# A change to a kernel

A Trainium2 kernel in raw Bass. Each change is traced through the code before it is run; then its result is given, and at the end why.

## The inputs

From the reference program:

~~~python
kernel_name = 'mk_adj_ffn_d1_adj_r2_1a37ab'
_drawn_inputs = setup_inputs
def setup_inputs(seed: int=0):
    np.random.seed(seed)
    _w = jnp.asarray
    def _rec_inputs():
        import jax
        import jax.numpy as jnp
        _gk = jax.random.key(seed)
        x = -0.0002422 + 1 * jax.random.normal(jax.random.fold_in(_gk, 1), (128, 128, 128), jnp.float32)
        _a = jax.random.bernoulli(jax.random.fold_in(_gk, 2), 0.125, (128, 128, 128))
        _a = jnp.logical_or(_a, jnp.swapaxes(_a, -1, -2))
        _a = jnp.logical_or(_a, jnp.eye(128, dtype=bool))
        adj = _a.astype(jnp.int32)
        return (x, adj)
    x, adj = _rec_inputs()
    def _L0_gnn_setup():
        import jax, jax.numpy as jnp
        import numpy as np
        NEG_INF = -9000000000000000.0
        LEAKY_SLOPE = 0.2
        key = jax.random.key(seed)
        k1, k2, k3, k4, k5, k6 = jax.random.split(key, 6)
        B, N, D = (256, 200, 128)
        hidden = jax.random.normal(k1, (B, N, D), dtype=jnp.float32)
        adj = jax.random.randint(k2, (B, N, N), 0, 5, dtype=jnp.int32)
        a0 = jax.random.normal(k3, (D,), dtype=jnp.float32)
        a1 = jax.random.normal(k4, (D,), dtype=jnp.float32)
        a2 = jax.random.normal(k5, (D,), dtype=jnp.float32)
        a3 = jax.random.normal(k6, (D,), dtype=jnp.float32)
        return {'hidden': hidden, 'adj': adj, 'a0': a0, 'a1': a1, 'a2': a2, 'a3': a3}
    _L0_gnn_all = _L0_gnn_setup()
    _L0_gnn_in = {k: v for k, v in _L0_gnn_all.items() if k in ('a0', 'a1', 'a2', 'a3')}
    del _L0_gnn_all
    def _L0_ffn_setup():
        import jax, jax.numpy as jnp
        import numpy as np
        D_MODEL = 128
        N_EXPERTS = 16
        HIDDEN = 256
        SCALE = 0.02
        key = jax.random.key(seed)
        ks = jax.random.split(key, 5)
        x = jax.random.normal(ks[0], (4, 4096, D_MODEL), dtype=jnp.float32)
        gate_w = jax.random.normal(ks[1], (D_MODEL, N_EXPERTS), dtype=jnp.float32) * SCALE
        gate_b = jnp.zeros((N_EXPERTS,), dtype=jnp.float32)
        w1 = jax.random.normal(ks[2], (N_EXPERTS, D_MODEL, HIDDEN), dtype=jnp.float32) * SCALE
        w2 = jax.random.normal(ks[3], (N_EXPERTS, D_MODEL, HIDDEN), dtype=jnp.float32) * SCALE
        w3 = jax.random.normal(ks[4], (N_EXPERTS, HIDDEN, D_MODEL), dtype=jnp.float32) * SCALE
        return {'x': x, 'gate_w': gate_w, 'gate_b': gate_b, 'w1': w1, 'w2': w2, 'w3': w3}
    _L0_ffn_all = _L0_ffn_setup()
    _L0_ffn_in = {k: v for k, v in _L0_ffn_all.items() if k in ('gate_w', 'gate_b', 'w1', 'w2', 'w3')}
    del _L0_ffn_all
    return {'x': x, 'adj': adj, 'L0_gnn_a0': _L0_gnn_in['a0'], 'L0_gnn_a1': _L0_gnn_in['a1'], 'L0_gnn_a2': _L0_gnn_in['a2'], 'L0_gnn_a3': _L0_gnn_in['a3'], 'L0_ffn_gate_w': _L0_ffn_in['gate_w'], 'L0_ffn_gate_b': _L0_ffn_in['gate_b'], 'L0_ffn_w1': _L0_ffn_in['w1'], 'L0_ffn_w2': _L0_ffn_in['w2'], 'L0_ffn_w3': _L0_ffn_in['w3']}
def setup_inputs(seed=0):
    import zlib
    import numpy as np
    out = dict(_drawn_inputs(seed))
    spreads = {'L0_ffn_gate_b': (0.0, 0.8)}
    factors = {'L0_ffn_gate_w': 8.0, 'L0_ffn_w1': 8.0, 'L0_ffn_w2': 8.0, 'L0_ffn_w3': 8.0}
    for name, (base, spread) in spreads.items():
        noise = np.random.default_rng([zlib.crc32(name.encode()), seed]).standard_normal(out[name].shape)
        drawn = base * np.exp(spread * noise) if base else spread * noise
        out[name] = jnp.asarray(drawn.astype(out[name].dtype))
    for name, factor in factors.items():
        out[name] = (out[name] * factor).astype(out[name].dtype)
    return out
~~~

## The kernel

This version passes the check below. Parts that the changes do not touch are left out, as marked.

~~~python
import concourse.bass as bass
from concourse import mybir
from contextlib import ExitStack
def gnn_then_moe(nc: bass.Bass, x, adj, a0, a1, a2, a3, gate_w, gate_b, w1, w2, w3, out):
    f32, bf16, i32, u32, u16 = (mybir.dt.float32, mybir.dt.bfloat16, mybir.dt.int32, mybir.dt.uint32,
                                mybir.dt.uint16)
    ALU, ACT, AX = mybir.AluOpType, mybir.ActivationFunctionType, mybir.AxisListType.X
    ds = bass.ds
    P = 128
    B, N, D = x.shape
    E, _, H = w1.shape
    K = 4
    T = 4
    G = B // T
    C = T * D
    TOP = 2
    EPS = 1e-5
    SLOPE = 0.2
    NEG_INF = -9e15
    TOKENS = B * N
    HC = H // P
    ROW = D + 4
    GATE, DEST = D, D + 1
    W2 = 2 * P
    EW = 2 * H + HC * D
    REGION = TOKENS + W2
    IDLE = E * REGION
    TILES = TOP * TOKENS // W2 + E
    NOWHERE = 2 * TOP * TOKENS
    HB, SB, XQ = 3, 3, 4
    dispatched = nc.dram_tensor("dispatched", (IDLE + W2, ROW), f32, kind="Internal").ap()
    results = nc.dram_tensor("results", (TOKENS * TOP, D), f32, kind="Internal").ap()
# ... lines 33 to 37 left out
    with ctx:
        def sb(name, shape, dt=f32):
            return ctx.enter_context(nc.sbuf_tensor(name, shape, dt))
        def pb(name, shape, dt=f32):
            return ctx.enter_context(nc.psum_tensor(name, shape, dt))
        def sem(name):
            return ctx.enter_context(nc.semaphore(name))
        X = sb("X", [P, B * D])
        wts = sb("wts", [P, E * EW])
        ident = sb("ident", [P, P])
        S = 8
# ... lines 49 to 54 left out
        stats1 = sb("stats1", [P, T, 6])
        stats2 = sb("stats2", [P, T, 6])
        mv = sb("mv", [P, 2, 2, T, 2])
        veps = sb("veps", [P, 2, 2, T])
        rstd = sb("rstd", [P, 2, 2, T])
        shift = sb("shift", [P, 2, 2, T])
        minus_half = sb("minus_half", [P, 2, T])
# ... lines 62 to 69 left out
        x2T = sb("x2T", [P, C])
        gwt = sb("gwt", [P, E])
# ... lines 72 to 76 left out
        ebase = sb("ebase", [P, E])
        onehot = sb("onehot", [P, 2, TOP, T * E])
        taken = sb("taken", [P, T * E], bf16)
        takensum = sb("takensum", [P, E])
        before = sb("before", [P, E], bf16)
        pos = sb("pos", [P, T * E])
        hit = sb("hit", [P, TOP, T * E])
        slot = sb("slot", [P, SB, TOP * T], i32)
        gap = sb("gap", [P, 2, T])
        e2 = sb("e2", [P, 2, T])
        den = sb("den", [P, T])
# ... lines 88 to 108 left out
        TURNS = 4
# ... lines 110 to 115 left out
        ZS = 4
        zin = late[:, 0:ZS * T * TOP * D].rearrange("p (u c) -> p u c", u=ZS)
        bank = [pb(f"bank{i}", [P, 512]) for i in range(4)]
        psS = pb("psS", [P, T, K * D])
        psT, psE, psO, psL = bank
# ... lines 121 to 132 left out
        s_st1 = sem("s_st1")
        s_ag1 = sem("s_ag1")
        s_ve = sem("s_ve")
        s_rs = sem("s_rs")
        s_sh = sem("s_sh")
        s_h = sem("s_h")
        s_hTp = sem("s_hTp")
        s_hT = sem("s_hT")
# ... lines 141 to 149 left out
        s_probT = sem("s_probT")
        s_O = sem("s_O")
        s_rinv = sem("s_rinv")
        s_x1 = sem("s_x1")
        s_st2 = sem("s_st2")
        s_ag2 = sem("s_ag2")
        s_x2 = sem("s_x2")
        s_x2Tp = sem("s_x2Tp")
        s_x2T = sem("s_x2T")
        s_L = sem("s_L")
# ... lines 160 to 164 left out
        s_cum = sem("s_cum")
        s_tsum = sem("s_tsum")
        s_before = sem("s_before")
        s_pos = sem("s_pos")
        s_hit = sem("s_hit")
        s_gap = sem("s_gap")
        s_e2 = sem("s_e2")
        s_den = sem("s_den")
        s_g1 = sem("s_g1")
        s_g2 = sem("s_g2")
        s_rows = sem("s_rows")
        s_scat = [sem(f"s_scat{i}") for i in range(SB)]
# ... lines 177 to 197 left out
        CONSTS = 11
        def stage_row(p, t, r):
            at = (t * TOP + r) * ROW
            return stage[:, p, at:at + ROW]
        def stage_v(p):
            return stage[:, p, :].rearrange("p (t r c) -> p t r c", t=T, r=TOP)
        def wait(eng, s, value):
            if not isinstance(value, int) or value > 0:
                eng.wait_ge(s, value)
        def wait_apart(eng, *waits):
            waits = [(s, v if isinstance(v, int) else eng.snap(v)) for s, v in waits]
            eng.wait_ge(s_const, CONSTS)
            for s, value in waits:
                wait(eng, s, value)
        LAST_LAG = 5
        def steps(body):
            for s in range(G + LAST_LAG):
                body(s, lambda lag: 0 <= s - lag < G)
        def norms(s):
            return slice(0 if s < G else 1, 2 if 0 <= s - 3 < G else 1)
        def tiles(eng, body, ahead):
            def fixed(j):
                body(j // S, j % S, lambda d: 0 <= j + d < TILES)
            for j in range(-ahead, S):
                fixed(j)
            with eng.Fori(1, TILES // S - 1) as n:
                for u in range(S):
                    body(n, u, lambda d: True)
            for j in range(TILES - S, TILES + 1):
                fixed(j)
        def done(eng, sems, n, u, d):
            wait(eng, sems[(u + d) % TURNS], n * (S // TURNS) + (u + d) // TURNS + 1)
# ... lines 230 to 232 left out
            def load_x(g):
                wait(sp, s_x[g % XQ], g // XQ * 16)
                sp.dma_start(X[:, ds(g * C, C)].rearrange("p (t d) -> p t d", t=T),
                             x_v[:, ds(g * T, T), :]).then_inc(s_x[g % XQ], 16)
            def load_adj(g):
                wait(sp, s_mask, g - 1)
                sp.dma_start(adjt[:, g % 2, :].rearrange("p (t d) -> p t d", t=T),
                             adj_v[:, ds(g * T, T), :]).then_inc(s_adj[g % 2], 16)
            def load_expert(e):
                sp.dma_start(wts[:, ds(e * EW, H)], w1[ds(e, 1), :, :].rearrange("e d h -> d (e h)")
                             ).then_inc(s_w, 16)
                sp.dma_start(wts[:, ds(e * EW + H, H)], w2[ds(e, 1), :, :].rearrange("e d h -> d (e h)")
                             ).then_inc(s_w, 16)
                sp.dma_start(wts[:, ds(e * EW + 2 * H, HC * D)].rearrange("p (c o) -> p c o", c=HC),
                             w3[ds(e, 1), :, :].rearrange("e (c p) o -> p (e c) o", p=P)).then_inc(s_w, 16)
# ... lines 248 to 272 left out
            def load_tile(j, u, n):
                wait(sp, s_z[u], n * 32)
                sp.sem_inc(s_turn, 1)
                row = sp.value_load(trow_i[0:1, ds(j, 1)], min_val=0, max_val=IDLE)
                sp.dma_start(xin[:, u, :, :], dispatched[ds(row, W2), :].rearrange("(k p) c -> p k c", p=P)
                             ).then_inc(s_in[u], 16)
                e = sp.value_load(texp_i[0:1, ds(j, 1)], min_val=0, max_val=E - 1)
                sp.dma_start(we[:, u, :], wts[:, ds(e * EW, EW)]).then_inc(s_we[u], 16)
# ... lines 281 to 287 left out
            def load_results(g, u, n):
                if not isinstance(n, int) or n > 0:
                    sp.wait_ge(s_sum, g - ZS + 1)
                sp.dma_start(zin[:, u, :].rearrange("p (t c) -> p t c", t=T),
                             results_v[:, ds(g * T, T), :]).then_inc(s_zin[u], 16)
# ... lines 293 to 298 left out
        def _(pool):
# ... lines 300 to 315 left out
            nc.gpsimd.affine_select(out=lower[:, :], in_=ones[:, :], compare_op=ALU.is_gt, fill=0.0,
                                    base=0, pattern=[[1, P]], channel_multiplier=-1).then_inc(s_const, 1)
            nc.gpsimd.memset(padding[:, :, DEST:DEST + 1].bitcast(i32), NOWHERE).then_inc(s_pad, 1)
            pool.wait_ge(s_const, 9)
            nc.gpsimd.tensor_scalar(ebase[:, :], eiota[:, :], float(REGION), None, ALU.mult).then_inc(s_const, 1)
            nc.gpsimd.memset(takensum[:, :], 0.0).then_inc(s_const, 1)
            def step(s, on):
                if s < G + 3:
                    ln = norms(s)
                    pool.wait_ge(s_ve, s + 1)
                    wait(pool, s_sh, s - 1)
                    nc.gpsimd.tensor_tensor(rstd[:, s % 2, ln, :], veps[:, s % 2, ln, :], minus_half[:, ln, :],
                                            ALU.pow).then_inc(s_rs, 1)
                if on(5):
                    g = s - 5
                    pool.wait_ge(s_rows, g + 1)
                    for r in range(TOP):
                        for t in range(T):
                            at = r * T + t
                            pool.indirect_dma_start(
                                dispatched[:, :], bass.IndirectOffsetOnAxis(ap=slot[:, g % SB, at:at + 1], axis=0),
                                stage_row(g % SB, t, r), None).then_inc(s_scat[g % SB], 16)
            steps(step)
            def tile_out(n, u, on):
                if on(-1):
                    done(pool, s_y, n, u, -1)
                    pool.sem_inc(s_turn2, 1)
                    u = (u - 1) % S
                    for k in range(2):
                        pool.indirect_dma_start(
                            results[:, :],
                            bass.IndirectOffsetOnAxis(ap=xin[:, u, k, DEST:DEST + 1].bitcast(i32), axis=0),
                            y[:, u, k, :], None, bounds_check=TOKENS * TOP - 1, oob_is_err=False
                        ).then_inc(s_z[u], 16)
            tiles(pool, tile_out, 0)
        @block.scalar
        def _(act):
            act.wait_ge(s_small, 6 * 16)
            act.wait_ge(s_const, CONSTS)
            def step(s, on):
                b = (s - 1) % 2
                if on(1):
                    g = s - 1
                    act.wait_ge(s_sh, s)
                    wait(act, s_O, g - HB + 1)
                    for t in range(T):
                        last = nc.scalar.activation(h[:, g % HB, t * D:(t + 1) * D], X[:, ds(g * C + t * D, D)],
                                                    ACT.Identity, scale=rstd[:, b, 0, t:t + 1],
                                                    bias=shift[:, b, 0, t:t + 1])
                    last.then_inc(s_h, 1)
                if on(4):
                    g = s - 4
                    act.wait_ge(s_sh, s)
                    wait(act, s_scat[g % SB], g // SB * (T * TOP * 16))
                    for t in range(T):
                        last = nc.scalar.activation(
                            stage_v(g % SB)[:, t, 0, 0:D], X[:, ds(g * C + t * D, D)], ACT.Identity,
                            scale=rstd[:, b, 1, t:t + 1], bias=shift[:, b, 1, t:t + 1])
                    last.then_inc(s_x2, 1)
                if on(1):
                    g = s - 1
                    act.wait_ge(s_hTp, g + 1)
                    wait(act, s_S, g)
                    nc.scalar.activation(hT[:, :], psT[:, :], ACT.Copy)
                if on(4):
                    g = s - 4
                    act.wait_ge(s_x2Tp, g + 1)
                    wait(act, s_L, g)
                    nc.scalar.activation(x2T[:, :], psE[:, :], ACT.Copy).then_inc(s_x2T, 1)
                if on(1):
                    for k in range(K):
                        last = nc.scalar.activation(hTa[:, k, :], psT[:, :], ACT.Copy, scale=acol[:, k:k + 1])
                    last.then_inc(s_hT, 1)
                if on(2):
                    g, p = s - 2, s % 2
                    act.wait_ge(s_nm, g + 1)
                    wait(act, s_rinv, g - 1)
                    for t in range(T):
                        c = slice(t * D, (t + 1) * D)
                        last = nc.scalar.activation(prob[:, p, c], prob[:, p, c], ACT.Exp,
                                                    bias=negmax[:, p, t:t + 1],
                                                    accum_out=rowsum[:, p, t:t + 1])
                    last.then_inc(s_prob, 1)
                    act.wait_ge(s_probTp, g + 1)
                    wait(act, s_O, g)
                    nc.scalar.activation(probT[:, :], psE[:, :], ACT.Copy).then_inc(s_probT, 1)
                if on(4):
                    g = s - 4
                    act.wait_ge(s_gap, g + 1)
                    wait(act, s_g2, g - 1)
                    nc.scalar.activation(e2[:, g % 2, :], gap[:, g % 2, :], ACT.Exp).then_inc(s_e2, 1)
            steps(step)
            def tile(n, u, on):
                w = u % 2
                if on(0):
                    done(act, s_hid, n, u, -2)
                    done(act, s_G, n, u, 0)
                    nc.scalar.activation(silu[:, w, :], psG[w], ACT.Silu).then_inc(s_silu[u % TURNS], 1)
                if on(1):
                    done(act, s_U, n, u, -1)
                    done(act, s_xTp, n, u, 1)
                    nc.scalar.activation(xT[:, 1 - w, :], psX[1 - w][:, 0:W2], ACT.Copy
                                         ).then_inc(s_xT[(u + 1) % TURNS], 1)
            tiles(act, tile, 1)
            def store(g):
                act.wait_ge(s_sum, g + 1)
                act.dma_start(out_v[:, ds(g * T, T), :],
                              X[:, ds(g * C, C)].rearrange("p (t d) -> p t d", t=T)).then_inc(s_out, 16)
# ... lines 424 to 427 left out
        def _(dve):
# ... lines 429 to 431 left out
            def bc_e(ap, shape):
                return ap.to_broadcast(shape)
            def step(s, on):
                if 0 < s < G + 4:
                    ln, b = norms(s - 1), (s - 1) % 2
                    dve.wait_ge(s_rs, s)
                    wait(dve, s_h, min(s - 2, G))
                    wait(dve, s_x2, s - 5)
                    v.scalar_tensor_tensor(shift[:, b, ln, :], mv[:, b, ln, :, 0], -1.0, rstd[:, b, ln, :],
                                           ALU.mult, ALU.mult).then_inc(s_sh, 1)
                if on(2):
                    g, p = s - 2, s % 2
                    dve.wait_ge(s_mask, g + 1)
                    dve.wait_ge(s_S, g + 1)
                if on(0):
                    dve.wait_ge(s_x[s % XQ], (s // XQ + 1) * 16)
                    wait(dve, s_ag1, s)
                for k in range(K):
                    if on(2):
# ... lines 451 to 454 left out
                        else:
                            dve.wait_ge(s_selk[k - 1], g + 1)
                            v.copy_predicated(sc, mask[:, p, k, :].rearrange("p (t d) -> p t d", t=T), of_k
                                              ).then_inc(s_selk[k] if k < K - 1 else s_sel, 1)
                    if on(0):
                        last = v.bn_stats(stats1[:, k, :], X[:, ds(s * C + k * D, D)])
                if on(0):
                    last.then_inc(s_st1, 1)
                if on(5):
                    g = s - 5
                    dve.wait_ge(s_e2, g + 1)
                    v.tensor_scalar(den[:, :], e2[:, g % 2, :], 1.0, None, ALU.add).then_inc(s_den, 1)
                if on(2):
# ... lines 468 to 470 left out
                    v.scalar_tensor_tensor(prob[:, p, :], score[:, p, :], SLOPE, score[:, p, :],
                                           ALU.mult, ALU.max).then_inc(s_leaky, 1)
                if on(5):
                    g = s - 5
                    dve.wait_ge(s_cum, g + 1)
                    v.tensor_tensor(pos[:, :].rearrange("p (t e) -> p t e", t=T),
                                    psL[:, T * E:2 * T * E].rearrange("p (t e) -> p t e", t=T),
                                    ebase[:, :].unsqueeze(1).to_broadcast([P, T, E]), ALU.add
                                    ).then_inc(s_pos, 1)
                    dve.wait_ge(s_tsum, g + 1)
                    v.tensor_tensor(before[:, :], before[:, :], takensum[:, :], ALU.add).then_inc(s_before, 1)
                if on(2):
                    g, p = s - 2, s % 2
                    dve.wait_ge(s_leaky, g + 1)
                    v.tensor_reduce(negmax[:, p, :], prob[:, p, :].rearrange("p (t d) -> p t d", t=T),
                                    AX, ALU.max, negate=True).then_inc(s_nm, 1)
                if on(5):
                    g = s - 5
                    grp = stage_v(g % SB)
                    dve.wait_ge(s_den, g + 1)
                    v.reciprocal(grp[:, :, 0, GATE], den[:, :]).then_inc(s_g1, 1)
                    dve.wait_ge(s_pos, g + 1)
                    v.tensor_tensor(hit[:, :, :], onehot[:, g % 2, :, :],
                                    pos[:, :].unsqueeze(1).to_broadcast([P, TOP, T * E]), ALU.mult
                                    ).then_inc(s_hit, 1)
                    dve.wait_ge(s_g1, g + 1)
                    v.tensor_tensor(grp[:, :, 1, GATE], e2[:, g % 2, :], grp[:, :, 0, GATE], ALU.mult
                                    ).then_inc(s_g2, 1)
                if on(0):
                    dve.wait_ge(s_st1, s + 1)
                    wait(dve, s_sh, s - 1)
                    for t in range(T):
                        last = v.bn_aggr(mv[:, s % 2, 0, t, :], stats1[:, t, :])
                    last.then_inc(s_ag1, 1)
                if on(5):
                    g = s - 5
                    dve.wait_ge(s_hit, g + 1)
                    wait(dve, s_scat[g % SB], g // SB * (T * TOP * 16))
                    with nc.allow_low_precision(reason="whole numbers under 2 ** 24"):
                        v.tensor_reduce(slot[:, g % SB, :], hit[:, :, :].rearrange("p r (t e) -> p (r t) e", t=T),
                                        AX, ALU.add).then_inc(s_rows, 1)
                if on(3):
                    g, q = s - 3, (s - 3) % 2
                    dve.wait_ge(s_prob, g + 1)
                    v.reciprocal(rinv[:, q, :], rowsum[:, q, :]).then_inc(s_rinv, 1)
                    dve.wait_ge(s_O, g + 1)
                    dve.wait_ge(s_rinv, g + 1)
# ... lines 518 to 522 left out
                    dve.wait_ge(s_x1, g + 1)
                    wait(dve, s_ag2, g)
                    for t in range(T):
                        last = v.bn_stats(stats2[:, t, :], X[:, ds(g * C + t * D, D)])
                    last.then_inc(s_st2, 1)
                if on(1):
                    g, q = s - 1, (s - 1) % 2
                    dve.wait_ge(s_adj[q], (g // 2 + 1) * 16)
                    wait(dve, s_leaky, g - 1)
                    v.tensor_scalar(score[:, q, :], adjt[:, q, :], 1.0, NEG_INF / SLOPE, ALU.not_equal, ALU.mult)
                if on(3):
                    g = s - 3
                    dve.wait_ge(s_st2, g + 1)
                    for t in range(T):
                        last = v.bn_aggr(mv[:, s % 2, 1, t, :], stats2[:, t, :])
                    last.then_inc(s_ag2, 1)
                if on(1):
                    for k in range(1, K):
                        last = v.tensor_scalar(mask[:, q, k, :], adjt[:, q, :], float(k + 1), None, ALU.is_equal)
                        if k == 1 and s < G + 3:
                            ln = norms(s)
                            wait(dve, s_ag1, min(s + 1, G))
                            wait(dve, s_ag2, s - 2)
                            v.tensor_scalar(veps[:, s % 2, ln, :], mv[:, s % 2, ln, :, 1], EPS, None, ALU.add
                                            ).then_inc(s_ve, 1)
                    last.then_inc(s_mask, 1)
                elif s < G + 3:
                    ln = norms(s)
                    wait(dve, s_ag1, min(s + 1, G))
                    wait(dve, s_ag2, s - 2)
                    v.tensor_scalar(veps[:, s % 2, ln, :], mv[:, s % 2, ln, :, 1], EPS, None, ALU.add
                                    ).then_inc(s_ve, 1)
                if on(4):
                    g = s - 4
                    grp = stage_v(g % SB)
                    oh = onehot[:, g % 2, :, :]
                    oh4 = oh.rearrange("p r (t e) -> p r t e", t=T)
                    dve.wait_ge(s_L, g + 1)
                    v.tensor_tensor(logit[:, :, :], psL[:, 0:T * E].rearrange("p (t e) -> p t e", t=T),
                                    gbias[:, :].unsqueeze(1).to_broadcast([P, T, E]), ALU.add
# ... lines 563 to 569 left out
                    v.tensor_copy(stage[:, g % SB, :].bitcast(i32).rearrange("p (t r c) -> p t r c", t=T, r=TOP)
                                  [:, :, :, DEST], dest[:, ds(g * (T * TOP), T * TOP)]
                                  .rearrange("p (t r) -> p t r", t=T))
# ... lines 573 to 575 left out
                    last.then_inc(s_bestix, 1)
                    v.tensor_tensor(gap[:, g % 2, :], best[:, :, 1], best[:, :, 0], ALU.subtract).then_inc(s_gap, 1)
                    dve.wait_ge(s_bestix, g + 1)
                    for r in range(TOP):
# ... lines 580 to 589 left out
            def link(ins):
                links[0] += 1
                ins.then_inc(s_mid, 1)
                dve.wait_ge(s_mid, links[0])
# ... lines 594 to 612 left out
            def tile(n, u, on):
                w = u % 2
                if on(0):
                    done(dve, s_Y, n, u, -2)
                    done(dve, s_U, n, u, 0)
                    done(dve, s_silu, n, u, 0)
                    v.tensor_tensor(hid[:, w, :], silu[:, w, :], psU[w], ALU.mult).then_inc(s_hid[u % TURNS], 1)
                if on(-1):
                    k = (u - 1) % S
                    done(dve, s_Y, n, u, -1)
                    for t in range(2):
                        last = v.tensor_scalar(y[:, k, t, :], psY[1 - w][:, t * D:(t + 1) * D],
                                               xin[:, k, t, GATE:GATE + 1], None, ALU.mult)
                    last.then_inc(s_y[k % TURNS], 1)
            tiles(dve, tile, 0)
            def add_results(g, u, n):
                xs = X[:, ds(g * C, C)].rearrange("p (t d) -> p t d", t=T)
                zs = zin[:, u, :].rearrange("p (t r d) -> p t r d", t=T, r=TOP)
                dve.wait_ge(s_zin[u], (n + 1) * 16)
                v.tensor_tensor(xs, xs, zs[:, :, 0], ALU.add).then_inc(s_add, 1)
                dve.wait_ge(s_add, g + 1)
                v.tensor_tensor(xs, xs, zs[:, :, 1], ALU.add).then_inc(s_sum, 1)
# ... lines 635 to 638 left out
        def _(pe):
            mm = nc.tensor.matmul
            pe.wait_ge(s_const, CONSTS)
            pe.wait_ge(s_small, 6 * 16)
            def step(s, on):
                if on(1):
                    g = s - 1
                    pe.wait_ge(s_h, g + 1)
                    wait(pe, s_hT, g)
                    for t in range(T):
                        last = nc.tensor.transpose(psT[:, t * D:(t + 1) * D], h[:, g % HB, t * D:(t + 1) * D],
                                                   ident[:, :])
                    last.then_inc(s_hTp, 1)
                if on(4):
                    g = s - 4
                    pe.wait_ge(s_x2, g + 1)
                    wait(pe, s_probT, min(s - 2, G))
                    for t in range(T):
                        last = nc.tensor.transpose(psE[:, t * D:(t + 1) * D], stage_v(g % SB)[:, t, 0, 0:D],
                                                   ident[:, :])
                    last.then_inc(s_x2Tp, 1)
                    pe.wait_ge(s_x2T, g + 1)
                    wait(pe, s_pos, g)
                    for t in range(T):
                        last = mm(psL[:, t * E:(t + 1) * E], x2T[:, t * D:(t + 1) * D], gwt[:, :],
                                  start=True, stop=True)
                    last.then_inc(s_L, 1)
                if on(1):
                    g = s - 1
                    pe.wait_ge(s_hT, g + 1)
                    wait(pe, s_sel, g)
                    for t in range(T):
                        last = mm(psS[:, t, :], hT[:, t * D:(t + 1) * D], hTa[:, :, t * D:(t + 1) * D],
                                  start=True, stop=True)
                    last.then_inc(s_S, 1)
                if on(2):
                    g, p = s - 2, s % 2
                    pe.wait_ge(s_prob, g + 1)
                    wait(pe, s_probT, g)
                    wait(pe, s_x2T, s - 3)
                    for t in range(T):
                        last = nc.tensor.transpose(psE[:, t * D:(t + 1) * D], prob[:, p, t * D:(t + 1) * D],
                                                   ident[:, :])
                    last.then_inc(s_probTp, 1)
                    pe.wait_ge(s_probT, g + 1)
                    wait(pe, s_x1, g)
                    for t in range(T):
                        c = slice(t * D, (t + 1) * D)
                        last = mm(psO[:, c], probT[:, c], h[:, g % HB, c], start=True, stop=True)
                    last.then_inc(s_O, 1)
                if on(4):
                    g = s - 4
                    pe.wait_ge(s_taken, g + 1)
                    wait(pe, s_before, g)
                    at = psL[:, T * E:2 * T * E]
                    mm(at, lower[:, :], taken[:, :], start=True, stop=False)
                    for t in range(T - 1):
                        n = T - 1 - t
                        mm(at[:, (t + 1) * E:].rearrange("p (t e) -> p t e", e=E), ones[:, :],
                           taken[:, t * E:(t + 1) * E].unsqueeze(1).to_broadcast([P, n, E]),
                           start=False, stop=False)
                    mm(at.rearrange("p (t e) -> p t e", e=E), ones[:, :],
                       before[:, :].unsqueeze(1).to_broadcast([P, T, E]), start=False, stop=True
                       ).then_inc(s_cum, 1)
            steps(step)
            pe.wait_ge(s_before, G)
            pe.wait_ge(s_pos, G)
            mm(psL[:, 0:E], ones[:, :], before[:, :], start=True, stop=True).then_inc(s_count, 1)
            pe.wait_ge(s_w, 3 * E * 16)
            pe.wait_ge(s_table, 1)
            def tile(n, u, on):
                w = u % 2
                if on(0):
                    done(pe, s_hid, n, u, -2)
                    done(pe, s_xT, n, u, 0)
                    wait(pe, s_we[u], (n + 1) * 16)
                    for half, out, s_out in ((0, psG[w], s_G), (1, psU[w], s_U)):
                        for c in range(HC):
                            last = mm(out[:, c * W2:(c + 1) * W2],
                                      we[:, u, half * H + c * P:half * H + (c + 1) * P], xT[:, w, :],
                                      start=True, stop=True)
                        last.then_inc(s_out[u % TURNS], 1)
                if on(1):
                    k = (u + 1) % S
                    done(pe, s_xT, n, u, -1)
                    wait(pe, s_in[k], (n + (u + 1) // S + 1) * 16)
                    for t in range(2):
                        last = nc.tensor.transpose(psX[1 - w][:, t * P:(t + 1) * P], xin[:, k, t, 0:D],
                                                   ident[:, :])
                    last.then_inc(s_xTp[k % TURNS], 1)
                if on(-1):
                    k = (u - 1) % S
                    done(pe, s_y, n, u, -3)
                    done(pe, s_hid, n, u, -1)
                    for t in range(2):
                        for c in range(HC):
                            at = c * W2 + t * P
                            last = mm(psY[1 - w][:, t * D:(t + 1) * D], hid[:, 1 - w, at:at + P],
                                      we[:, k, 2 * H + c * D:2 * H + (c + 1) * D],
                                      start=(c == 0), stop=(c == HC - 1))
                    last.then_inc(s_Y[k % TURNS], 1)
            tiles(pe, tile, 1)
_INS = ['x', 'adj', 'L0_gnn_a0', 'L0_gnn_a1', 'L0_gnn_a2', 'L0_gnn_a3', 'L0_ffn_gate_w', 'L0_ffn_gate_b',
        'L0_ffn_w1', 'L0_ffn_w2', 'L0_ffn_w3']
_OUTS = [((128, 128, 128), 'float32')]
def kernel(**inputs):
# ... lines 745 to 750 left out
    for name in _INS:
        a = _np.ascontiguousarray(inputs[name])
        arrays[f"in_{name}_dram"] = a
        args.append(nc.dram_tensor(f"in_{name}_dram", a.shape, _mybir.dt.from_np(a.dtype), kind="ExternalInput").ap())
    for i, (shape, dtype) in enumerate(_OUTS):
        dt = _mybir.dt.from_np(_np.dtype(dtype))
        args.append(nc.dram_tensor(f"out_{i}_dram", shape, dt, kind="ExternalOutput").ap())
# ... lines 758 to 762 left out
~~~

## The check

Each version is built for the chip and then run in the instruction-level simulator with its race detector on. The run must end, and the outputs must be finite and agree with the reference within bounds. A version can fail by a data race, a semaphore race, a deadlock, NaN or inf, wrong values, a read of memory that it has not written, or a refusal by the build. The simulator fills memory that was never written with NaN and refuses most reads of bytes that still belong to an earlier tile.

## Change 1, to the kernel above

~~~diff
--- before.py
+++ after.py
@@ -173,6 +173,7 @@
         s_g1 = sem("s_g1")
         s_g2 = sem("s_g2")
         s_rows = sem("s_rows")
+        s_slot = sem("s_slot")
         s_scat = [sem(f"s_scat{i}") for i in range(SB)]
         s_pad = sem("s_pad")
         s_count = sem("s_count")
@@ -209,12 +210,12 @@
             eng.wait_ge(s_const, CONSTS)
             for s, value in waits:
                 wait(eng, s, value)
-        LAST_LAG = 5
+        LAST_LAG = 6
         def steps(body):
             for s in range(G + LAST_LAG):
                 body(s, lambda lag: 0 <= s - lag < G)
         def norms(s):
-            return slice(0 if s < G else 1, 2 if 0 <= s - 3 < G else 1)
+            return slice(0 if s < G else 1, 2 if 0 <= s - 4 < G else 1)
         def tiles(eng, body, ahead):
             def fixed(j):
                 body(j // S, j % S, lambda d: 0 <= j + d < TILES)
@@ -320,15 +321,17 @@
             nc.gpsimd.tensor_scalar(ebase[:, :], eiota[:, :], float(REGION), None, ALU.mult).then_inc(s_const, 1)
             nc.gpsimd.memset(takensum[:, :], 0.0).then_inc(s_const, 1)
             def step(s, on):
-                if s < G + 3:
-                    ln = norms(s)
+                if s < G + 4:
+                    ln, b = norms(s), s % 2
                     pool.wait_ge(s_ve, s + 1)
                     wait(pool, s_sh, s - 1)
-                    nc.gpsimd.tensor_tensor(rstd[:, s % 2, ln, :], veps[:, s % 2, ln, :], minus_half[:, ln, :],
+                    nc.gpsimd.tensor_tensor(rstd[:, b, ln, :], veps[:, b, ln, :], minus_half[:, ln, :],
                                             ALU.pow).then_inc(s_rs, 1)
-                if on(5):
-                    g = s - 5
+                if on(6):
+                    g = s - 6
                     pool.wait_ge(s_rows, g + 1)
+                    pool.wait_ge(s_slot, g + 1)
+                    pool.wait_ge(s_g2, g + 1)
                     for r in range(TOP):
                         for t in range(T):
                             at = r * T + t
@@ -353,32 +356,14 @@
             act.wait_ge(s_small, 6 * 16)
             act.wait_ge(s_const, CONSTS)
             def step(s, on):
-                b = (s - 1) % 2
-                if on(1):
-                    g = s - 1
-                    act.wait_ge(s_sh, s)
-                    wait(act, s_O, g - HB + 1)
-                    for t in range(T):
-                        last = nc.scalar.activation(h[:, g % HB, t * D:(t + 1) * D], X[:, ds(g * C + t * D, D)],
-                                                    ACT.Identity, scale=rstd[:, b, 0, t:t + 1],
-                                                    bias=shift[:, b, 0, t:t + 1])
-                    last.then_inc(s_h, 1)
-                if on(4):
-                    g = s - 4
-                    act.wait_ge(s_sh, s)
-                    wait(act, s_scat[g % SB], g // SB * (T * TOP * 16))
-                    for t in range(T):
-                        last = nc.scalar.activation(
-                            stage_v(g % SB)[:, t, 0, 0:D], X[:, ds(g * C + t * D, D)], ACT.Identity,
-                            scale=rstd[:, b, 1, t:t + 1], bias=shift[:, b, 1, t:t + 1])
-                    last.then_inc(s_x2, 1)
+                b = s % 2
                 if on(1):
                     g = s - 1
                     act.wait_ge(s_hTp, g + 1)
                     wait(act, s_S, g)
                     nc.scalar.activation(hT[:, :], psT[:, :], ACT.Copy)
-                if on(4):
-                    g = s - 4
+                if on(5):
+                    g = s - 5
                     act.wait_ge(s_x2Tp, g + 1)
                     wait(act, s_L, g)
                     nc.scalar.activation(x2T[:, :], psE[:, :], ACT.Copy).then_inc(s_x2T, 1)
@@ -386,6 +371,11 @@
                     for k in range(K):
                         last = nc.scalar.activation(hTa[:, k, :], psT[:, :], ACT.Copy, scale=acol[:, k:k + 1])
                     last.then_inc(s_hT, 1)
+                if on(6):
+                    g = s - 6
+                    act.wait_ge(s_gap, g + 1)
+                    wait(act, s_g2, g - 1)
+                    nc.scalar.activation(e2[:, g % 2, :], gap[:, g % 2, :], ACT.Exp).then_inc(s_e2, 1)
                 if on(2):
                     g, p = s - 2, s % 2
                     act.wait_ge(s_nm, g + 1)
@@ -396,14 +386,28 @@
                                                     bias=negmax[:, p, t:t + 1],
                                                     accum_out=rowsum[:, p, t:t + 1])
                     last.then_inc(s_prob, 1)
+                if on(0):
+                    act.wait_ge(s_sh, s + 1)
+                    wait(act, s_O, s - HB + 1)
+                    for t in range(T):
+                        last = nc.scalar.activation(h[:, s % HB, t * D:(t + 1) * D], X[:, ds(s * C + t * D, D)],
+                                                    ACT.Identity, scale=rstd[:, b, 0, t:t + 1],
+                                                    bias=shift[:, b, 0, t:t + 1])
+                    last.then_inc(s_h, 1)
+                if on(2):
+                    g = s - 2
                     act.wait_ge(s_probTp, g + 1)
                     wait(act, s_O, g)
                     nc.scalar.activation(probT[:, :], psE[:, :], ACT.Copy).then_inc(s_probT, 1)
                 if on(4):
                     g = s - 4
-                    act.wait_ge(s_gap, g + 1)
-                    wait(act, s_g2, g - 1)
-                    nc.scalar.activation(e2[:, g % 2, :], gap[:, g % 2, :], ACT.Exp).then_inc(s_e2, 1)
+                    act.wait_ge(s_sh, s + 1)
+                    wait(act, s_scat[g % SB], g // SB * (T * TOP * 16))
+                    for t in range(T):
+                        last = nc.scalar.activation(
+                            stage_v(g % SB)[:, t, 0, 0:D], X[:, ds(g * C + t * D, D)], ACT.Identity,
+                            scale=rstd[:, b, 1, t:t + 1], bias=shift[:, b, 1, t:t + 1])
+                    last.then_inc(s_x2, 1)
             steps(step)
             def tile(n, u, on):
                 w = u % 2
@@ -432,13 +436,6 @@
             def bc_e(ap, shape):
                 return ap.to_broadcast(shape)
             def step(s, on):
-                if 0 < s < G + 4:
-                    ln, b = norms(s - 1), (s - 1) % 2
-                    dve.wait_ge(s_rs, s)
-                    wait(dve, s_h, min(s - 2, G))
-                    wait(dve, s_x2, s - 5)
-                    v.scalar_tensor_tensor(shift[:, b, ln, :], mv[:, b, ln, :, 0], -1.0, rstd[:, b, ln, :],
-                                           ALU.mult, ALU.mult).then_inc(s_sh, 1)
                 if on(2):
                     g, p = s - 2, s % 2
                     dve.wait_ge(s_mask, g + 1)
@@ -460,59 +457,67 @@
                         last = v.bn_stats(stats1[:, k, :], X[:, ds(s * C + k * D, D)])
                 if on(0):
                     last.then_inc(s_st1, 1)
-                if on(5):
-                    g = s - 5
-                    dve.wait_ge(s_e2, g + 1)
-                    v.tensor_scalar(den[:, :], e2[:, g % 2, :], 1.0, None, ALU.add).then_inc(s_den, 1)
+                if on(6):
+                    g = s - 6
+                    dve.wait_ge(s_cum, g + 1)
+                    v.tensor_tensor(pos[:, :].rearrange("p (t e) -> p t e", t=T),
+                                    psL[:, T * E:2 * T * E].rearrange("p (t e) -> p t e", t=T),
+                                    ebase[:, :].unsqueeze(1).to_broadcast([P, T, E]), ALU.add
+                                    ).then_inc(s_pos, 1)
                 if on(2):
                     g, p = s - 2, s % 2
                     dve.wait_ge(s_sel, g + 1)
                     wait(dve, s_probTp, g - 1)
                     v.scalar_tensor_tensor(prob[:, p, :], score[:, p, :], SLOPE, score[:, p, :],
                                            ALU.mult, ALU.max).then_inc(s_leaky, 1)
-                if on(5):
-                    g = s - 5
-                    dve.wait_ge(s_cum, g + 1)
-                    v.tensor_tensor(pos[:, :].rearrange("p (t e) -> p t e", t=T),
-                                    psL[:, T * E:2 * T * E].rearrange("p (t e) -> p t e", t=T),
-                                    ebase[:, :].unsqueeze(1).to_broadcast([P, T, E]), ALU.add
-                                    ).then_inc(s_pos, 1)
-                    dve.wait_ge(s_tsum, g + 1)
-                    v.tensor_tensor(before[:, :], before[:, :], takensum[:, :], ALU.add).then_inc(s_before, 1)
+                if on(0):
+                    dve.wait_ge(s_st1, s + 1)
+                    wait(dve, s_sh, s - 1)
+                    for t in range(T):
+                        last = v.bn_aggr(mv[:, s % 2, 0, t, :], stats1[:, t, :])
+                    last.then_inc(s_ag1, 1)
+                if s < G + 4:
+                    ln, b = norms(s), s % 2
+                    wait(dve, s_ag1, min(s + 1, G))
+                    wait(dve, s_ag2, s - 3)
+                    wait(dve, s_rs, s - 1)
+                    v.tensor_scalar(veps[:, b, ln, :], mv[:, b, ln, :, 1], EPS, None, ALU.add).then_inc(s_ve, 1)
                 if on(2):
                     g, p = s - 2, s % 2
                     dve.wait_ge(s_leaky, g + 1)
                     v.tensor_reduce(negmax[:, p, :], prob[:, p, :].rearrange("p (t d) -> p t d", t=T),
                                     AX, ALU.max, negate=True).then_inc(s_nm, 1)
-                if on(5):
-                    g = s - 5
-                    grp = stage_v(g % SB)
-                    dve.wait_ge(s_den, g + 1)
-                    v.reciprocal(grp[:, :, 0, GATE], den[:, :]).then_inc(s_g1, 1)
+                if on(6):
+                    g = s - 6
                     dve.wait_ge(s_pos, g + 1)
                     v.tensor_tensor(hit[:, :, :], onehot[:, g % 2, :, :],
                                     pos[:, :].unsqueeze(1).to_broadcast([P, TOP, T * E]), ALU.mult
                                     ).then_inc(s_hit, 1)
-                    dve.wait_ge(s_g1, g + 1)
-                    v.tensor_tensor(grp[:, :, 1, GATE], e2[:, g % 2, :], grp[:, :, 0, GATE], ALU.mult
-                                    ).then_inc(s_g2, 1)
-                if on(0):
-                    dve.wait_ge(s_st1, s + 1)
-                    wait(dve, s_sh, s - 1)
-                    for t in range(T):
-                        last = v.bn_aggr(mv[:, s % 2, 0, t, :], stats1[:, t, :])
-                    last.then_inc(s_ag1, 1)
-                if on(5):
-                    g = s - 5
+                    dve.wait_ge(s_tsum, g + 1)
+                    v.tensor_tensor(before[:, :], before[:, :], takensum[:, :], ALU.add).then_inc(s_before, 1)
+                if on(6):
+                    g = s - 6
+                    grp = stage_v(g % SB)
+                    dve.wait_ge(s_e2, g + 1)
+                    v.tensor_scalar(den[:, :], e2[:, g % 2, :], 1.0, None, ALU.add).then_inc(s_den, 1)
                     dve.wait_ge(s_hit, g + 1)
                     wait(dve, s_scat[g % SB], g // SB * (T * TOP * 16))
                     with nc.allow_low_precision(reason="whole numbers under 2 ** 24"):
                         v.tensor_reduce(slot[:, g % SB, :], hit[:, :, :].rearrange("p r (t e) -> p (r t) e", t=T),
-                                        AX, ALU.add).then_inc(s_rows, 1)
+                                        AX, ALU.add).then_inc(s_slot, 1)
+                    dve.wait_ge(s_den, g + 1)
+                    v.reciprocal(grp[:, :, 0, GATE], den[:, :]).then_inc(s_g1, 1)
                 if on(3):
                     g, q = s - 3, (s - 3) % 2
                     dve.wait_ge(s_prob, g + 1)
                     v.reciprocal(rinv[:, q, :], rowsum[:, q, :]).then_inc(s_rinv, 1)
+                if on(6):
+                    g = s - 6
+                    dve.wait_ge(s_g1, g + 1)
+                    v.tensor_tensor(grp[:, :, 1, GATE], e2[:, g % 2, :], grp[:, :, 0, GATE], ALU.mult
+                                    ).then_inc(s_g2, 1)
+                if on(3):
+                    g, q = s - 3, (s - 3) % 2
                     dve.wait_ge(s_O, g + 1)
                     dve.wait_ge(s_rinv, g + 1)
                     for t in range(T):
@@ -520,11 +525,6 @@
                         last = v.scalar_tensor_tensor(xs, psO[:, t * D:(t + 1) * D], rinv[:, q, t:t + 1], xs,
                                                       ALU.mult, ALU.add)
                     last.then_inc(s_x1, 1)
-                    dve.wait_ge(s_x1, g + 1)
-                    wait(dve, s_ag2, g)
-                    for t in range(T):
-                        last = v.bn_stats(stats2[:, t, :], X[:, ds(g * C + t * D, D)])
-                    last.then_inc(s_st2, 1)
                 if on(1):
                     g, q = s - 1, (s - 1) % 2
                     dve.wait_ge(s_adj[q], (g // 2 + 1) * 16)
@@ -532,28 +532,32 @@
                     v.tensor_scalar(score[:, q, :], adjt[:, q, :], 1.0, NEG_INF / SLOPE, ALU.not_equal, ALU.mult)
                 if on(3):
                     g = s - 3
-                    dve.wait_ge(s_st2, g + 1)
-                    for t in range(T):
-                        last = v.bn_aggr(mv[:, s % 2, 1, t, :], stats2[:, t, :])
-                    last.then_inc(s_ag2, 1)
+                    dve.wait_ge(s_x1, g + 1)
+                    wait(dve, s_ag2, g)
+                    for t in range(T):
+                        last = v.bn_stats(stats2[:, t, :], X[:, ds(g * C + t * D, D)])
+                    last.then_inc(s_st2, 1)
                 if on(1):
+                    g, q = s - 1, (s - 1) % 2
                     for k in range(1, K):
                         last = v.tensor_scalar(mask[:, q, k, :], adjt[:, q, :], float(k + 1), None, ALU.is_equal)
-                        if k == 1 and s < G + 3:
-                            ln = norms(s)
-                            wait(dve, s_ag1, min(s + 1, G))
-                            wait(dve, s_ag2, s - 2)
-                            v.tensor_scalar(veps[:, s % 2, ln, :], mv[:, s % 2, ln, :, 1], EPS, None, ALU.add
-                                            ).then_inc(s_ve, 1)
                     last.then_inc(s_mask, 1)
-                elif s < G + 3:
-                    ln = norms(s)
-                    wait(dve, s_ag1, min(s + 1, G))
-                    wait(dve, s_ag2, s - 2)
-                    v.tensor_scalar(veps[:, s % 2, ln, :], mv[:, s % 2, ln, :, 1], EPS, None, ALU.add
-                                    ).then_inc(s_ve, 1)
-                if on(4):
-                    g = s - 4
+                if s < G + 4:
+                    ln, b = norms(s), s % 2
+                    dve.wait_ge(s_rs, s + 1)
+                    wait(dve, s_h, min(s - 1, G))
+                    wait(dve, s_x2, s - 5)
+                    v.scalar_tensor_tensor(shift[:, b, ln, :], mv[:, b, ln, :, 0], -1.0, rstd[:, b, ln, :],
+                                           ALU.mult, ALU.mult).then_inc(s_sh, 1)
+                if on(3):
+                    g = s - 3
+                    dve.wait_ge(s_st2, g + 1)
+                    wait(dve, s_sh, s)
+                    for t in range(T):
+                        last = v.bn_aggr(mv[:, (s + 1) % 2, 1, t, :], stats2[:, t, :])
+                    last.then_inc(s_ag2, 1)
+                if on(5):
+                    g = s - 5
                     grp = stage_v(g % SB)
                     oh = onehot[:, g % 2, :, :]
                     oh4 = oh.rearrange("p r (t e) -> p r t e", t=T)
@@ -569,7 +573,7 @@
                     last.then_inc(s_best, 1)
                     v.tensor_copy(stage[:, g % SB, :].bitcast(i32).rearrange("p (t r c) -> p t r c", t=T, r=TOP)
                                   [:, :, :, DEST], dest[:, ds(g * (T * TOP), T * TOP)]
-                                  .rearrange("p (t r) -> p t r", t=T))
+                                  .rearrange("p (t r) -> p t r", t=T)).then_inc(s_rows, 1)
                     dve.wait_ge(s_best, g + 1)
                     for t in range(T):
                         last = v.max_index(bestix[:, t, :], best[:, t, :], logit[:, t, :])
@@ -643,28 +647,6 @@
             def step(s, on):
                 if on(1):
                     g = s - 1
-                    pe.wait_ge(s_h, g + 1)
-                    wait(pe, s_hT, g)
-                    for t in range(T):
-                        last = nc.tensor.transpose(psT[:, t * D:(t + 1) * D], h[:, g % HB, t * D:(t + 1) * D],
-                                                   ident[:, :])
-                    last.then_inc(s_hTp, 1)
-                if on(4):
-                    g = s - 4
-                    pe.wait_ge(s_x2, g + 1)
-                    wait(pe, s_probT, min(s - 2, G))
-                    for t in range(T):
-                        last = nc.tensor.transpose(psE[:, t * D:(t + 1) * D], stage_v(g % SB)[:, t, 0, 0:D],
-                                                   ident[:, :])
-                    last.then_inc(s_x2Tp, 1)
-                    pe.wait_ge(s_x2T, g + 1)
-                    wait(pe, s_pos, g)
-                    for t in range(T):
-                        last = mm(psL[:, t * E:(t + 1) * E], x2T[:, t * D:(t + 1) * D], gwt[:, :],
-                                  start=True, stop=True)
-                    last.then_inc(s_L, 1)
-                if on(1):
-                    g = s - 1
                     pe.wait_ge(s_hT, g + 1)
                     wait(pe, s_sel, g)
                     for t in range(T):
@@ -674,22 +656,31 @@
                 if on(2):
                     g, p = s - 2, s % 2
                     pe.wait_ge(s_prob, g + 1)
-                    wait(pe, s_probT, g)
-                    wait(pe, s_x2T, s - 3)
+                    wait(pe, s_x2T, s - 5)
                     for t in range(T):
                         last = nc.tensor.transpose(psE[:, t * D:(t + 1) * D], prob[:, p, t * D:(t + 1) * D],
                                                    ident[:, :])
                     last.then_inc(s_probTp, 1)
+                if on(0):
+                    pe.wait_ge(s_h, s + 1)
+                    wait(pe, s_hT, s)
+                    for t in range(T):
+                        last = nc.tensor.transpose(psT[:, t * D:(t + 1) * D], h[:, s % HB, t * D:(t + 1) * D],
+                                                   ident[:, :])
+                    last.then_inc(s_hTp, 1)
+                if on(2):
+                    g = s - 2
                     pe.wait_ge(s_probT, g + 1)
                     wait(pe, s_x1, g)
                     for t in range(T):
                         c = slice(t * D, (t + 1) * D)
                         last = mm(psO[:, c], probT[:, c], h[:, g % HB, c], start=True, stop=True)
                     last.then_inc(s_O, 1)
-                if on(4):
-                    g = s - 4
+                if on(5):
+                    g = s - 5
                     pe.wait_ge(s_taken, g + 1)
                     wait(pe, s_before, g)
+                    wait(pe, s_pos, g)
                     at = psL[:, T * E:2 * T * E]
                     mm(at, lower[:, :], taken[:, :], start=True, stop=False)
                     for t in range(T - 1):
@@ -700,6 +691,19 @@
                     mm(at.rearrange("p (t e) -> p t e", e=E), ones[:, :],
                        before[:, :].unsqueeze(1).to_broadcast([P, T, E]), start=False, stop=True
                        ).then_inc(s_cum, 1)
+                if on(4):
+                    g = s - 4
+                    pe.wait_ge(s_x2, g + 1)
+                    wait(pe, s_probT, min(s - 1, G))
+                    for t in range(T):
+                        last = nc.tensor.transpose(psE[:, t * D:(t + 1) * D], stage_v(g % SB)[:, t, 0, 0:D],
+                                                   ident[:, :])
+                    last.then_inc(s_x2Tp, 1)
+                    pe.wait_ge(s_x2T, g + 1)
+                    for t in range(T):
+                        last = mm(psL[:, t * E:(t + 1) * E], x2T[:, t * D:(t + 1) * D], gwt[:, :],
+                                  start=True, stop=True)
+                    last.then_inc(s_L, 1)
             steps(step)
             pe.wait_ge(s_before, G)
             pe.wait_ge(s_pos, G)
~~~

### Trace

1. The diff, in its order.
 - New semaphore `s_slot`.
 - `LAST_LAG` goes from 5 to 6, and `norms` uses `s - 4`.
 - Pool: `rstd` runs for s < G+4. The scatter has lag 6 and waits on `s_rows`, `s_slot` and `s_g2`.
 - ACT: h moves to lag 0, x2T to lag 5 and e2 to lag 6. x2 stays at lag 4 but is last in the step.
 - DVE: `shift` is late in the step and `veps` early. The routing tail moves to lags 5 and 6. `stats2` is aggregated into `mv[(s+1)%2, 1]`. `s_rows` moves to the DEST copy.
 - PE: order S(s-1), prob transposes(s-2), h transposes(s), O(s-2), cum(s-5), x2 transposes and L(s-4). `wait(pe, s_pos, g)` leaves the L block and enters the cum block.

2. Norm buffers. G = 32. At s=0, `norms` gives 0:1, at s=4 it gives 0:2, at s=32..35 it gives 1:2. `mv[:, (s+1)%2, 1]` for group s-3 is read at step s+1, where `s - 4` names the same group. The `veps` wait `s_ag2 >= s-3` counts group s-4. At s=4 that is 1, which is right. Aggregation waits `s_sh >= s`, so the old reader of that slot, shift(s-1), has finished.

3. Does Pool overwrite `rstd[b]` while ACT reads it? Step s replaces step s-2, read by h(s-2) and x2(s-6). Pool waits `s_ve >= s+1`. DVE before that waits for S(s-2), whose input needs h(s-2). In the tail it waits for cum(s-6), and cum(s-6) follows L(s-6), hence x2(s-6). At s=10 that covers h(8) and x2(4); at s=35, x2(29). Closed. `shift` waits `s_h >= s-1` and `s_x2 >= s-5` directly.

4. Is there a cycle? Middle trip s=10.
 - DVE selects group 8, needing S(8) from PE step 9. pos(4) needs cum(4), also PE step 9. e2(4) needs ACT step 10, whose earlier waits are hTp(9), S(8), x2Tp(5) and L(4), all from PE step 9 or earlier.
 - x1(7) needs O(7), PE step 9. shift(10) needs Pool `rstd` step 10, which follows `veps`. ACT h(10) then follows, and PE hTp(10).
 - PE L(6) at step 10 waits x2T(6), issued by ACT in step 11 after hT(10) and S(9). hTp(10), which hT(10) needs, and S(9) come earlier in PE step 10. No cycle.
 - First trip: ACT h(0) needs sh=1, which needs rs=1, ve=1, ag1=1. Last trip s=37: only lag 6 runs, group 31, with cum(31) from PE step 36. It ends.

5. `psE` is shared by prob and x2 transposes. At s=10 the prob transposes wait only `s_x2T >= 5`, yet PE in step 9 already waited `s_x2T >= 6` before L(5), so ACT has finished reading. The removed `s_probT` wait is likewise covered by PE's wait before O(7). The x2 transposes wait `s_probT >= 9`, so group 8 is out. `psT` for h(10) waits `s_hT >= 10`. Closed.

6. `stage` and `slot`, three deep. x2(6) waits for all 128*2 = 256 of `s_scat[0]`, meaning groups 0 and 3 have landed. The DEST and GATE writes come after L(6), which came after x2(6), so they inherit that wait. The scatter for g needs DEST (`s_rows`), `slot` (`s_slot`) and both gates (`s_g2`, after `s_g1`). x2 data precedes L and so DEST. Closed.

7. e2 and gap, two deep: e2(g) waits `s_g2 >= g-1`, so g2(g-2) has read that slot. gap(g) is written after DVE waited `s_e2 >= g-1` in the previous step. `before` is rewritten after DVE waited `s_cum`. The lines producing `taken` and `takensum` are partly left out; their relative lags are unchanged, so nothing is decided there.

8. `psL` is one `[P, 512]` fp32 tensor, exactly one 2 KiB bank. L writes columns 0:64, cum writes 64:128, and DVE reads the first part for `logit` and the second for `pos`. Before the change L(g) waited `s_pos >= g`, so pos(g-1) had been read before PE wrote that bank again.
 Now at PE step 10: cum(5) waits `s_taken >= 6`, `s_before >= 5` and `s_pos >= 5`, so pos(4) is done. Then come the x2 transposes of group 6, then L(6), which waits only `s_x2T >= 7`. pos(5) is read by DVE in step 11 after `s_cum >= 6`.

9. Does another chain order pos(5) against L(6)? For pos(5) before L(6): L(6) needs x2T(6), early in ACT step 11; ACT's waits up to there include `s_sh >= 11` from DVE step 10, hTp(10), S(9), x2Tp(6) and L(5). None needs DVE's pos in step 11. PE's own `s_pos >= 5` stops at pos(4).
 For L(6) before pos(5): DVE in step 11 waits S(9), which precedes L(6) in PE order, and cum(5), which also precedes it. No `s_L >= 7` is waited until logit(6), later in the step. The pair is unordered both ways, for every such group.

10. What does that mean? The bytes differ, but the Trainium skill's PSUM page says a TensorE write and a VectorE access in one bank and quadrant collide even at disjoint columns, and it asks for guarding by bank. Both span all 128 partitions, so all quadrants coincide. L also has `start=True`, which clears the written bits of the whole bank, though not the data. Values would survive in the simulator.
 The other pairs on this bank are ordered: logit(5) precedes taken(5), cum(5) and L(6); cum(6) waits pos(5).
 On the usual timing L(6) follows two ACT copies, while pos(5) follows several 512-wide DVE operations, so real overlap is possible rather than certain. An ordering-based detector needs no overlap in time.

11. Weighing: lags, counts, slot reuse and progress close. The one fault is the relocated `s_pos` wait, leaving DVE's pos(g-1) read and PE's L(g) write unordered in `psL`'s bank. The forecast is a PSUM bank conflict reported as a data race. A pass remains possible if bank conflicts are judged only by actual timing.

Verdict before the run: it fails with a data race (chance of passing: 36 in 100).

### Result

The version failed with a data race.

~~~text
PsumBankConflict: PSUM bank conflict (core 0): PE WRITE(bank3) and the earlier DVE READ(bank3) both use PSUM bank 3, partitions 0-31, and nothing orders them: the earlier instruction is DVE instruction #168 and engine PE is only synchronized with DVE instructions through #158.
Prior Instruction I-3844 : DVE TensorTensor wait:S[s_cum]>=1 out=[dt.float32@pos_set:[[64, 128], [1, 64]]] in=[dt.float32@bank3_set+64:[[512, 128], [1, 64]], dt.float32@ebase_set:[[16, 128], [0, 4], [1, 16]]] op=AluOpType.add  update:S[s_pos]++1
Current Instruction I-7107 :  PE Matmult wait:S[s_x2T]>=2 out=[dt.float32@bank3_set:[[512, 128], [1, 16]]] in=[dt.float32@gwt_set:[[16, 128], [1, 16]], dt.float32@x2T_set:[[512, 128], [1, 128]]] start_tensor_calc=True stop_tensor_calc=True tile_size=(128, 128) tile_position=(0, 0) 
~~~

## Trying a fix

Step 9 found this fault. The message's PE Matmult with `s_x2T` >= 2 is the first of L(1), at PE step 5; the TensorTensor with `s_cum` >= 1, DVE #168, is pos(0), at DVE step 6. PE's knowledge of DVE ends at #158. `bank3` is `psL`.

~~~diff
--- before.py
+++ after.py
@@ -701,4 +701,5 @@
                     last.then_inc(s_x2Tp, 1)
                     pe.wait_ge(s_x2T, g + 1)
+                    wait(pe, s_pos, g)
                     for t in range(T):
                         last = mm(psL[:, t * E:(t + 1) * E], x2T[:, t * D:(t + 1) * D], gwt[:, :],
~~~

L(g) again follows pos(g-1), so the bank's read ends first. The risk is a cycle, since pos(s-5) now runs in DVE step s+1. It needs S(s-1) and cum(s-5), both ahead of L(s-4) in PE step s, and DVE step s needs only L(s-5). At s=35 the count 31 comes from DVE step 36. No cycle shows; a fault in left-out lines, or one hidden so far, remains possible. Chance of passing: 85 in 100.

The patched version passed the check.

The check passes, and the patched version was not run on a chip. The added wait cures the fault: each L(g) with g above 0 now follows pos(g-1). It gives up the overlap of L(g) with that read, while the new lags and the block order stay. The wait on `s_pos` in the cum block is now implied by the one in the preceding L block. It was left in place, and no run tested its removal.

## Why change 1 failed

The rule comes from the message and from the Trainium skill's PSUM page: two engines on one bank and quadrant conflict even at disjoint columns. Before the change, `wait(pe, s_pos, g)` in the L block protected these accesses. On a chip an overlap in time would raise `PSUM_COLLISION` and could corrupt the read positions (not run).

The trace in hindsight. The forecast of the trace was right. Step 9 decided it: it tested both directions and found no chain that orders L(6) and pos(5). Step 8 had named the lost `s_pos` wait. Step 7 and the `taken` link in step 10 rest partly on left-out lines. The first result settles step 11's doubt whether the check needs a real overlap in time: the message objects that "nothing orders them". The pass of the patched version fits step 11's finding that the relocated wait was the one fault.

To carry over. When a block that accesses PSUM is moved or its waits are shared out anew, list each bank and 32-partition quadrant it reads or writes. Then check, by bank and quadrant and not by column, that every other engine's access there is ordered before or after each of its accesses.
